# A change to a kernel

A Trainium2 kernel in Tile. Each change is traced through the code before it is run; then its result is given, and at the end why.

## The inputs

From the reference program:

~~~python
kernel_name = 'mk_conv_preact_d2_conv_nchw128_7b6f99'
~~~

The reference program's inputs, by name, type and shape:

~~~text
x: float32 [16, 128, 64, 64]
L0_conv_w_is: float32 [512, 128]
L0_conv_b_is: float32 [512]
L0_conv_w_ss: float32 [512, 128, 2]
L0_conv_b_ss: float32 [512]
L1_conv_pre_w: float32 [4, 128]
L1_conv_pre_b: float32 [4]
L1_conv_q_weights: float32 [2, 4, 3]
L1_conv_post_w: float32 [128, 4]
L1_conv_post_b: float32 [128]
~~~

## The kernel

This version passes the check below.

~~~python
import math
from contextlib import ExitStack
import numpy as np
import concourse.bass as bass
import concourse.tile as tile
from concourse import mybir
from concourse.masks import make_identity
from concourse._compat import with_exitstack
F32 = mybir.dt.float32
AF = mybir.ActivationFunctionType
ALU = mybir.AluOpType
PSUM = bass.MemoryType.PSUM
P = 128
NB = 16
NH = 64
NW = 64
SLOTS = 32
PAIRS = SLOTS // 2
NC = PAIRS * NB
RING = 40
ROWS = 4
BLOCK = ROWS * NW
CHUNK = 2 * BLOCK
EARLY = 24
LEAST = 128
AHEAD = RING - SLOTS
BAND = NW + 1
NSTEP = BAND + NW + SLOTS - 1
EPS = 1e-5
ROUND = 12582912.0
TWO_PI = float(np.nextafter(np.float32(2.0 * math.pi), np.float32(0.0)))
GO, GF, GI, GG = 0, 1, 2, 3
FUNC = {GO: AF.Sigmoid, GF: AF.Sigmoid, GI: AF.Sigmoid, GG: AF.Tanh}
ORDER = (GF, GI, GG, GO)
def constants():
    group = np.kron(np.eye(32), np.full((4, 4), 0.25))
    signs = [(1, 1 - 2 * (s >> 2 & 1), 1 - 2 * (s >> 1 & 1), 1 - 2 * (s & 1)) for s in range(8)]
    bits = np.array([[i >> (3 - w) & 1 for w in range(4)] for i in range(16)])
    expand = np.zeros((16, 16))
    angle = np.zeros((4, 16))
    shift = np.zeros((16, 1))
    for s, sg in enumerate(signs):
        for j in range(16):
            n = int(np.dot(sg, bits[j])) % 4
            expand[2 * s, j] = (1, 0, -1, 0)[n] / 8
            expand[2 * s + 1, j] = (0, 1, 0, -1)[n] / 8
        angle[:, 2 * s] = angle[:, 2 * s + 1] = np.array(sg) / 4
        shift[2 * s] = 0.25
    mask = np.kron(np.eye(8), np.ones((16, 1)))
    src = np.arange(16)
    for w in range(4):
        c, t = 8 >> w, 8 >> ((w + 2) % 4)
        src = np.array([src[i ^ t] if i & c else src[i] for i in range(16)])
    sign = np.zeros((4, 16))
    for i in range(16):
        sign[:, src[i]] = 1 - 2 * bits[i]
    wide = np.concatenate([group, np.tile(expand, (8, 1)), mask, np.tile(shift, (8, 1))], axis=1)
    four = np.concatenate([angle, np.tile(angle, (1, 8)), np.tile(sign, (1, 8))], axis=1)
    return wide.astype(np.float32), four.astype(np.float32)
@with_exitstack
def kernel_body(
    ctx: ExitStack,
    tc: tile.TileContext,
    x: bass.AP,
    w_is: bass.AP,
    b_is: bass.AP,
    w_ss: bass.AP,
    b_ss: bass.AP,
    pre_w: bass.AP,
    pre_b: bass.AP,
    q_weights: bass.AP,
    post_w: bass.AP,
    post_b: bass.AP,
    wide: bass.AP,
    four: bass.AP,
    out: bass.AP,
):
    nc = tc.nc
    xv = x.rearrange("b c h w -> b c (h w)")
    ov = out.rearrange("b c h w -> b c (h w)")
    const = ctx.enter_context(tc.tile_pool(name="const", bufs=1))
    dram = ctx.enter_context(tc.tile_pool(name="dram", bufs=1, space=bass.MemoryType.DRAM))
    ring = const.tile([P, RING // ROWS, NB, BLOCK], F32, name="ring")
    NLOW = NH - RING
    low = dram.tile([NB, P, NLOW * NW], F32, name="low")
    wide_sb = const.tile([P, 153], F32, name="wide_sb")
    group = wide_sb[:, 0:128]
    expand = wide_sb[:, 128:144]
    mask = wide_sb[:, 144:152]
    shift = wide_sb[:, 152:153]
    mean1 = const.tile([P, NB], F32, name="mean1")
    rstd1 = const.tile([P, NB], F32, name="rstd1")
    mean2 = const.tile([P, NB], F32, name="mean2")
    rstd2 = const.tile([P, NB], F32, name="rstd2")
    NG2 = NH // 4
    stats = const.tile([P, NB, NG2, 6], F32, name="stats")
    w_theta = const.tile([P, 128], F32, name="w_theta")
    w_image = const.tile([P, NB, 48], F32, name="w_image")
    b_image = const.tile([P, NB], F32, name="b_image")
    b_theta = const.tile([P, 1], F32, name="b_theta")
    w_amp = const.tile([P, 2, 128], F32, name="w_amp")
    w_out = const.tile([P, 128], F32, name="w_out")
    b_out = const.tile([P, 1], F32, name="b_out")
    def block(r):
        return (r + AHEAD if r < SLOTS else r - SLOTS) // ROWS
    def channel_stats(mv, b, n):
        nc.vector.bn_aggr(mv[:, b, :], stats[:, b, 0:n].rearrange("p g s -> p (g s)"))
    def finish_stats(pool, psum, mv, mean, rstd, which):
        ps = psum.tile([P, NB], F32, name=f"gm{which}", tag="small")
        nc.tensor.matmul(ps, lhsT=group, rhs=mv[:, :, 0], start=True, stop=True)
        nc.vector.tensor_copy(mean, ps)
        var = pool.tile([P, NB], F32, name=f"var{which}", tag="gn_var")
        nc.vector.tensor_sub(var, mv[:, :, 0], mean)
        nc.vector.tensor_mul(var, var, var)
        nc.vector.tensor_add(var, var, mv[:, :, 1])
        ps = psum.tile([P, NB], F32, name=f"gv{which}", tag="small")
        nc.tensor.matmul(ps, lhsT=group, rhs=var, start=True, stop=True)
        nc.vector.tensor_scalar_add(var, ps, EPS)
        sd = pool.tile([P, NB], F32, name=f"sd{which}", tag="gn_sd")
        nc.scalar.activation(sd, var, AF.Sqrt)
        r0 = pool.tile([P, NB], F32, name=f"r0{which}", tag="gn_r0")
        nc.vector.reciprocal(r0, sd)
        nc.vector.tensor_mul(sd, r0, r0)
        nc.vector.tensor_mul(sd, sd, var)
        nc.vector.tensor_scalar(sd, sd, -0.5, 1.5, ALU.mult, ALU.add)
        nc.vector.tensor_mul(rstd, r0, sd)
    with ExitStack() as scan:
        wpool = scan.enter_context(tc.tile_pool(name="wpool", bufs=1))
        wxT = wpool.tile([P, 512], F32, name="wxT")
        w0T = wpool.tile([P, 512], F32, name="w0T")
        w1T = wpool.tile([P, 512], F32, name="w1T")
        wsT = wpool.tile([P, 512], F32, name="wsT")
        bias = wpool.tile([P, 4], F32, name="bias")
        hinv = wpool.tile([P, NH], F32, name="hinv")
        cinv = wpool.tile([P, NH], F32, name="cinv")
        small = scan.enter_context(tc.tile_pool(name="small", bufs=2))
        gates = scan.enter_context(tc.tile_pool(name="gates", bufs=1))
        ps_small = scan.enter_context(tc.tile_pool(name="ps_small", bufs=1, space=PSUM))
        def inv_step(j):
            ps = ps_small.tile([P, 4], F32, name=f"inv_ps{j}", tag="small")
            for g in range(4):
                nc.tensor.matmul(
                    ps[:, g : g + 1],
                    lhsT=wsT[:, g * 128 : (g + 1) * 128],
                    rhs=hinv[:, j : j + 1],
                    start=True,
                    stop=True,
                )
            yield
            ac = small.tile([P, 4], F32, name=f"inv_a{j}", tag="inv_a")
            for g in ORDER:
                nc.scalar.activation(
                    ac[:, g : g + 1], ps[:, g : g + 1], FUNC[g], bias=bias[:, g : g + 1]
                )
            yield
            ig = small.tile([P, 2], F32, name=f"inv_i{j}", tag="inv_i")
            nc.gpsimd.tensor_mul(ig[:, 0:1], ac[:, GF : GF + 1], cinv[:, j : j + 1])
            nc.gpsimd.tensor_mul(ig[:, 1:2], ac[:, GI : GI + 1], ac[:, GG : GG + 1])
            nc.gpsimd.tensor_add(cinv[:, j + 1 : j + 2], ig[:, 0:1], ig[:, 1:2])
            th = small.tile([P, 1], F32, name=f"inv_t{j}", tag="inv_t")
            nc.scalar.activation(th, cinv[:, j + 1 : j + 2], AF.Tanh)
            yield
            nc.gpsimd.tensor_mul(hinv[:, j + 1 : j + 2], th, ac[:, GO : GO + 1])
        with ExitStack() as prep:
            pp = prep.enter_context(tc.tile_pool(name="prep", bufs=1))
            rest_pool = prep.enter_context(tc.tile_pool(name="rest", bufs=6))
            ps_prep = prep.enter_context(tc.tile_pool(name="ps_prep", bufs=2, space=PSUM))
            wx_n = pp.tile([P, 4, P], F32, name="wx_n")
            ws_n = pp.tile([P, 4, 2 * P], F32, name="ws_n")
            nc.scalar.dma_start(out=wx_n, in_=w_is.rearrange("(g o) c -> o g c", o=P))
            nc.scalar.dma_start(out=ws_n, in_=w_ss.rearrange("(g o) c k -> o g (c k)", o=P))
            b0 = pp.tile([P, 4], F32, name="b0")
            b1 = pp.tile([P, 4], F32, name="b1")
            nc.scalar.dma_start(out=b0, in_=b_is.rearrange("(g o) -> o g", o=P))
            nc.scalar.dma_start(out=b1, in_=b_ss.rearrange("(g o) -> o g", o=P))
            nc.scalar.dma_start(out=wide_sb, in_=wide)
            four_sb = pp.tile([4, 272], F32, name="four_sb")
            nc.scalar.dma_start(out=four_sb, in_=four)
            qw = pp.tile([P, 24], F32, name="qw")
            nc.scalar.dma_start(
                out=qw, in_=q_weights.rearrange("l w a -> (l w a)").partition_broadcast(P)
            )
            prew = pp.tile([4, P], F32, name="prew")
            preb = pp.tile([4, 1], F32, name="preb")
            postT = pp.tile([4, P], F32, name="postT")
            nc.scalar.dma_start(out=prew, in_=pre_w)
            nc.scalar.dma_start(out=preb, in_=pre_b.rearrange("(w one) -> w one", one=1))
            nc.scalar.dma_start(out=postT, in_=post_w.rearrange("o w -> w o"))
            nc.scalar.dma_start(out=b_out, in_=post_b.rearrange("(o one) -> o one", one=1))
            ident = pp.tile([P, P], F32, name="ident")
            make_identity(nc, ident)
            for g in range(4):
                for n, (dst, src) in enumerate(
                    ((wxT, wx_n[:, g, :]), (w0T, ws_n[:, g, 0::2]), (w1T, ws_n[:, g, 1::2]))
                ):
                    tp = ps_prep.tile([P, P], F32, name=f"tp{g}_{n}", tag="tp")
                    nc.tensor.transpose(tp, src, ident)
                    nc.scalar.copy(dst[:, g * 128 : (g + 1) * 128], tp)
            nc.vector.tensor_add(wsT, w0T, w1T)
            nc.vector.tensor_add(bias, b0, b1)
            nc.vector.memset(hinv[:, 0:1], 0.0)
            nc.vector.memset(cinv[:, 0:1], 0.0)
            q3 = qw.rearrange("p (n a) -> p a n", a=3)
            ang = pp.tile([P, 2, 3, 8], F32, name="ang")
            nc.vector.tensor_add(ang[:, 1, 0, :], q3[:, 0, :], q3[:, 2, :])
            nc.vector.tensor_sub(ang[:, 1, 1, :], q3[:, 0, :], q3[:, 2, :])
            nc.vector.tensor_copy(ang[:, 1, 2, :], q3[:, 1, :])
            nc.vector.tensor_scalar(
                ang[:, 0], ang[:, 1], 1.0 / (4.0 * math.pi), 0.25, ALU.mult, ALU.add
            )
            nc.vector.tensor_scalar_mul(ang[:, 1], ang[:, 1], 1.0 / (4.0 * math.pi))
            rnd = pp.tile([P, 2, 3, 8], F32, name="rnd")
            nc.vector.tensor_scalar(rnd, ang, ROUND, ROUND, ALU.add, ALU.subtract)
            nc.vector.tensor_sub(ang, ang, rnd)
            trig = pp.tile([P, 2, 3, 8], F32, name="trig")
            nc.scalar.activation(trig, ang, AF.Sin, scale=TWO_PI)
            co = gates.tile([P, 8, 8], F32, name="co")
            nc.vector.tensor_mul(co[:, 0], trig[:, 0, 0, :], trig[:, 0, 2, :])
            nc.vector.tensor_mul(co[:, 1], trig[:, 1, 0, :], trig[:, 0, 2, :])
            nc.vector.tensor_mul(co[:, 2], trig[:, 0, 1, :], trig[:, 1, 2, :])
            nc.vector.tensor_mul(co[:, 3], trig[:, 1, 1, :], trig[:, 1, 2, :])
            nc.vector.tensor_scalar_mul(co[:, 4:8], co[:, 0:4], -1.0)
            tp = ps_prep.tile([P, 16], F32, name="wt_ps", tag="tp")
            nc.tensor.matmul(tp, lhsT=prew, rhs=four_sb[:, 0:16], start=True, stop=True)
            nc.gpsimd.memset(w_image, 0.0)
            for j in range(8):
                nc.scalar.copy(w_theta[:, 16 * j : 16 * j + 16], tp)
            tp = ps_prep.tile([P, 1], F32, name="bt_ps", tag="tp")
            nc.tensor.matmul(tp, lhsT=four_sb[:, 16:144], rhs=preb, start=True, stop=True)
            nc.vector.tensor_add(b_theta, tp, shift)
            tp = ps_prep.tile([P, P], F32, name="wo_ps", tag="tp")
            nc.tensor.matmul(tp, lhsT=four_sb[:, 144:272], rhs=postT, start=True, stop=True)
            nc.scalar.copy(w_out, tp)
            cur = gates.tile([P, 2, 16], F32, name="amp_in")
            nc.vector.tensor_copy(cur[:, 0], expand)
            nc.vector.memset(cur[:, 1], 0.0)
            def rotate(s, l, w):
                d = gates.tile([P, 2, 16], F32, name=f"amp{l}{w}", tag=f"amp{w % 2}")
                n = 4 * l + w
                A, B, D, E, _nA, nB, nD, nE = (co[:, i, n : n + 1] for i in range(8))
                sv = s.rearrange("p c (h q l) -> p c h q l", q=2, l=8 >> w)
                dv = d.rearrange("p c (h q l) -> p c h q l", q=2, l=8 >> w)
                sm = s.rearrange("p c (h q l) -> p (c h) q l", q=2, l=8 >> w)
                dm = d.rearrange("p c (h q l) -> p (c h) q l", q=2, l=8 >> w)
                nc.vector.tensor_scalar_mul(d, s, A)
                def add(to, by, of):
                    nc.vector.scalar_tensor_tensor(to, of, by, to, ALU.mult, ALU.add)
                add(dm[:, :, 0], nD, sm[:, :, 1])
                add(dm[:, :, 1], D, sm[:, :, 0])
                for q in range(2):
                    add(dv[:, 0, :, q], (B, nB)[q], sv[:, 1, :, q])
                    add(dv[:, 1, :, q], (nB, B)[q], sv[:, 0, :, q])
                    add(dv[:, 0, :, q], E, sv[:, 1, :, 1 - q])
                    add(dv[:, 1, :, q], nE, sv[:, 0, :, 1 - q])
                return d
            def cnot(s, c, t):
                d = gates.tile([P, 2, 16], F32, name=f"cnot{c}", tag=f"amp{c % 2}")
                for ri in range(2):
                    sv = s[:, ri].rearrange("p (a b c d) -> p a b c d", a=2, b=2, c=2)
                    dv = d[:, ri].rearrange("p (a b c d) -> p a b c d", a=2, b=2, c=2)
                    def at(v, cv, tv):
                        k = [slice(None)] * 5
                        k[1 + c] = cv
                        if tv is not None:
                            k[1 + t] = tv
                        return v[tuple(k)]
                    nc.vector.tensor_copy(at(dv, 0, None), at(sv, 0, None))
                    nc.vector.tensor_copy(at(dv, 1, 0), at(sv, 1, 1))
                    nc.vector.tensor_copy(at(dv, 1, 1), at(sv, 1, 0))
                return d
            def circuit(cur):
                for w in range(4):
                    cur = rotate(cur, 0, w)
                    yield
                for w in range(4):
                    cur = cnot(cur, w, (w + 1) % 4)
                    yield
                for w in range(4):
                    cur = rotate(cur, 1, w)
                    yield
                flat = cur.rearrange("p c a -> p (c a)")
                for g in range(8):
                    nc.vector.tensor_scalar_mul(
                        w_amp[:, g // 4, 32 * (g % 4) : 32 * (g % 4) + 32], flat, mask[:, g : g + 1]
                    )
                yield
            steps = circuit(cur)
            mv1 = pp.tile([P, NB, 2], F32, name="mv1")
            done = 0
            for b in range(NB):
                n = SLOTS * NW
                for k0, k1, at in ((AHEAD // ROWS, RING // ROWS, 0), (0, AHEAD // ROWS, n)):
                    nc.sync.dma_start(
                        out=ring[:, k0:k1, b, :],
                        in_=xv[b, :, at : at + (k1 - k0) * BLOCK].rearrange("c (k n) -> c k n", n=BLOCK),
                    )
                of = [ring[:, k : k + 2, b, :] for k in range(0, RING // ROWS, 2)]
                for k in range(RING * NW, NH * NW, CHUNK):
                    rest = rest_pool.tile([P, CHUNK], F32, name=f"rest{b}_{k}", tag="rest")
                    nc.sync.dma_start(out=rest, in_=xv[b, :, k : k + CHUNK])
                    of.append(rest)
                for k, v in enumerate(of):
                    nc.vector.bn_stats(stats[:, b, k, :], v)
                channel_stats(mv1, b, len(of))
                while done * NB < EARLY * (b + 1):
                    for _ in inv_step(done):
                        pass
                    done += 1
            finish_stats(pp, ps_small, mv1, mean1, rstd1, 1)
        work = scan.enter_context(tc.tile_pool(name="work", bufs=1))
        ps_gate = scan.enter_context(tc.tile_pool(name="ps_gate", bufs=7, space=PSUM))
        hst = [work.tile([P, 2, NC], F32, name=f"hst{i}") for i in range(2)]
        cst = work.tile([P, 2, NC], F32, name="cst")
        xns = [work.tile([P, 2, NC], F32, name=f"xn{i}") for i in range(2)]
        dst = [work.tile([P, 2, NC], F32, name=f"diff{i}") for i in range(2)]
        edge = work.tile([P, NW, NB], F32, name="edge")
        none = work.tile([P, NB], F32, name="none")
        nc.gpsimd.memset(none, 0.0)
        for v in (*hst, cst, *xns, *dst):
            nc.gpsimd.memset(v, 0.0)
        origin = ring[:, 0, 0, 0:1]
        def active(t):
            return max(0, t - BAND - NW + 1), min(t + 1, SLOTS)
        def columns(t):
            lo, hi = active(t)
            return lo // 2 * NB, (hi + 1) // 2 * NB
        def wide(t):
            a, b = columns(t)
            a, b = max(0, min(a, b - LEAST)), max(b, min(NC, a + LEAST))
            return a, b
        def diagonal(t, band, q, j0, j1):
            j = j0
            while j < j1:
                odd = (j + AHEAD // 2 * (1 - band)) % 2
                n = 1 if odd or j + 1 == j1 else (j1 - j) // 2 * 2
                r = 2 * j + q + AHEAD * (1 - band)
                at = r // ROWS * NB * BLOCK + r % ROWS * NW + t - BAND * band - 2 * j - q
                dims = [[BLOCK, NB]]
                if n > 1:
                    dims = [[NB * BLOCK - ROWS, n // 2], [2 * NW - 2, 2]] + dims
                yield j, n, bass.AP(origin.tensor, origin.offset + at, [list(origin.ap[0])] + dims)
                j += n
        def slots(t, band):
            return max(0, t - BAND * band - NW + 1), min(SLOTS, t - BAND * band + 1)
        def over(v, n):
            if n == 1:
                return v
            return v.unsqueeze(1).unsqueeze(1).to_broadcast([P, n // 2, 2, NB])
        def by_pairs(v, q, j, n):
            v = v[:, q, j * NB : (j + n) * NB]
            return v if n == 1 else v.rearrange("p (k h i) -> p k h i", h=2, i=NB)
        def normalised(t):
            xn = xns[t % 2]
            for band in range(2):
                s0, s1 = slots(t, band)
                j0, j1 = max(0, s0 - 1 + s0 % 2) // 2, (s1 + 1) // 2
                for j, n, x0 in diagonal(t, band, 0, j0, j1):
                    nc.gpsimd.tensor_sub(by_pairs(xn, 0, j, n), x0, over(mean1, n))
                j0, j1 = s0 // 2, s1 // 2
                uppers = diagonal(t, band, 0, j0, j1)
                for (j, n, lower), (_, _, upper) in zip(diagonal(t, band, 1, j0, j1), uppers):
                    nc.gpsimd.tensor_sub(by_pairs(xn, 1, j, n), lower, upper)
            a, b = columns(t)
            v = xn[:, :, a:b].rearrange("p q (j i) -> p q j i", i=NB)
            n = (b - a) // NB
            r = rstd1.unsqueeze(1).unsqueeze(1).to_broadcast([P, 2, n, NB])
            nc.gpsimd.tensor_mul(v, v, r)
        def gate_ps(t):
            a, b = wide(t)
            ps = {}
            for g in ORDER:
                ps[g] = ps_gate.tile([P, 2, NC], F32, name=f"ps{t}_{g}", tag="gate")
                nc.tensor.matmul(
                    ps[g][:, :, a:b],
                    lhsT=wxT[:, g * 128 : (g + 1) * 128],
                    rhs=xns[t % 2][:, :, a:b],
                    start=True,
                    stop=True,
                )
            return ps
        def one_slot(v, s):
            j = s // 2 * NB
            return v[:, s % 2, j : j + NB]
        def begin(copy, v, s, of, r):
            copy(one_slot(v, s), of[:, r : r + 1].to_broadcast([P, NB]))
        def differences(t, now, diff):
            a, b = columns(t)
            nc.vector.tensor_sub(diff[:, 1, a:b], now[:, 1, a:b], now[:, 0, a:b])
            if a == 0:
                above = edge[:, t - BAND, :] if BAND <= t < BAND + NW else none
                nc.gpsimd.tensor_sub(diff[:, 0, 0:NB], above, now[:, 0, 0:NB])
            a1 = max(a, NB)
            if a1 < b:
                nc.gpsimd.tensor_sub(diff[:, 0, a1:b], now[:, 1, a1 - NB : b - NB], now[:, 0, a1:b])
        def residual(t, new):
            for band in range(2):
                s0, s1 = slots(t, band)
                for q in range(2):
                    j0, j1 = (s0 + 1 - q) // 2, (s1 + 1 - q) // 2
                    for j, n, x1 in diagonal(t, band, q, j0, j1):
                        nc.gpsimd.tensor_add(x1, x1, by_pairs(new, q, j, n))
            for g in range(NG2):
                if t == 4 * g + 3 + (NW - 1 if 4 * g < SLOTS else BAND + NW - 1 - SLOTS):
                    waiting.extend((g, i) for i in range(NB))
                    if 4 * g < NLOW:
                        nc.sync.dma_start(
                            out=low[:, :, 4 * g * NW : (4 * g + 4) * NW].rearrange("b c n -> c b n"),
                            in_=ring[:, block(4 * g)],
                        )
        def statistics(n):
            for _ in range(min(len(waiting), n)):
                g, i = waiting.pop(0)
                q = block(4 * g)
                nc.vector.bn_stats(stats[:, i, g, :], ring[:, q, i, :])
                if i == NB - 1 and 4 * g < NLOW:
                    nc.sync.dma_start(
                        out=ring[:, q],
                        in_=xv[:, :, (RING + 4 * g) * NW : (RING + 4 * g + 4) * NW].rearrange(
                            "b c n -> c b n"
                        ),
                    )
        def step(t, ps):
            a, b = columns(t)
            a0, b0 = wide(t)
            now, new, diff = hst[t % 2], hst[(t + 1) % 2], dst[t % 2]
            inv = inv_step(EARLY + t) if t < NH - 1 - EARLY else iter(())
            def product(g, half, w, rhs):
                nc.tensor.matmul(
                    ps[g][:, half, a0:b0],
                    lhsT=w[:, g * 128 : (g + 1) * 128],
                    rhs=rhs[:, a0:b0],
                    start=False,
                    stop=True,
                    skip_group_check=True,
                )
            def add(g):
                v = ps[g][:, 1, a:b]
                nc.vector.tensor_add(v, v, both[g][:, a:b])
            def activate(g):
                to = act[GG] if g == GG else ps[g]
                nc.scalar.activation(
                    to[:, :, a:b], ps[g][:, :, a:b], FUNC[g], bias=bias[:, g : g + 1]
                )
            differences(t, now, diff)
            for g in ORDER:
                product(g, 0, wsT, now[:, 0])
            next(inv, None)
            if t > SLOTS:
                next(steps, None)
            statistics(6)
            if t:
                residual(t - 1, now)
            if t + 2 < NSTEP:
                normalised(t + 2)
            both = {}
            for g in ORDER:
                both[g] = work.tile([P, NC], F32, name=f"both{t}_{g}", tag=f"both{g}")
                nc.scalar.copy(both[g][:, a:b], ps[g][:, 0, a:b])
            act = {g: ps[g] for g in ORDER}
            act[GG] = work.tile([P, 2, NC], F32, name=f"g{t}", tag="g")
            for g in (GF, GI):
                product(g, 1, w1T, diff[:, 1])
            for g in (GF, GI):
                product(g, 0, w0T, diff[:, 0])
            for g in (GG, GO):
                product(g, 1, w1T, diff[:, 1])
                product(g, 0, w0T, diff[:, 0])
            add(GF)
            activate(GF)
            add(GI)
            activate(GI)
            next(inv, None)
            add(GG)
            activate(GG)
            c = cst[:, :, a:b]
            nc.vector.tensor_mul(c, c, act[GF][:, :, a:b])
            add(GO)
            activate(GO)
            next(inv, None)
            later = gate_ps(t + 1) if t + 1 < NSTEP else None
            ig = act[GI][:, :, a:b]
            nc.vector.tensor_mul(ig, ig, act[GG][:, :, a:b])
            th = act[GG]
            for q in range(2):
                nc.vector.tensor_add(c[:, q], c[:, q], ig[:, q])
                nc.scalar.activation(th[:, q, a:b], c[:, q], AF.Tanh)
            fresh = [
                (s, SLOTS * band + s)
                for band in range(2)
                for s in [t + 1 - BAND * band]
                if 0 <= s < SLOTS
            ]
            for q in range(2):
                nc.vector.tensor_mul(new[:, q, a:b], th[:, q, a:b], act[GO][:, q, a:b])
                for s, r in fresh:
                    if s % 2 == q:
                        begin(nc.vector.tensor_copy, new, s, hinv, r)
                        begin(nc.scalar.copy, cst, s, cinv, r)
            next(inv, None)
            if SLOTS - 1 <= t < SLOTS - 1 + NW:
                nc.gpsimd.tensor_copy(edge[:, t - SLOTS + 1, :], one_slot(new, SLOTS - 1))
            return later
        waiting = []
        begin(nc.gpsimd.tensor_copy, hst[0], 0, hinv, 0)
        begin(nc.gpsimd.tensor_copy, cst, 0, cinv, 0)
        with tc.manual_schedule():
            normalised(0)
            normalised(1)
            ps = gate_ps(0)
            for t in range(NSTEP):
                ps = step(t, ps)
            residual(NSTEP - 1, hst[NSTEP % 2])
        for g, i in waiting:
            nc.vector.bn_stats(stats[:, i, g, :], ring[:, block(4 * g), i, :])
        mv2 = small.tile([P, NB, 2], F32, name="mv2")
        for b in range(NB):
            channel_stats(mv2, b, NG2)
        finish_stats(small, ps_small, mv2, mean2, rstd2, 2)
        nc.vector.tensor_mul(
            w_image[:, :, 16:32],
            w_theta[:, 0:16].unsqueeze(1).to_broadcast([P, NB, 16]),
            rstd2.unsqueeze(2).to_broadcast([P, NB, 16]),
        )
        mr = small.tile([P, NB], F32, name="mr", tag="gn_var")
        nc.vector.tensor_mul(mr, mean2, rstd2)
        ps = ps_small.tile([P, NB], F32, name="mr_ps", tag="small")
        nc.tensor.matmul(ps, lhsT=w_theta, rhs=mr, start=True, stop=True)
        nc.vector.tensor_sub(b_image, b_theta.to_broadcast([P, NB]), ps)
    lowp = ctx.enter_context(tc.tile_pool(name="lowp", bufs=3))
    trp = ctx.enter_context(tc.tile_pool(name="trp", bufs=2))
    ps_t = ctx.enter_context(tc.tile_pool(name="ps_t", bufs=2, space=PSUM))
    ps_a = ctx.enter_context(tc.tile_pool(name="ps_a", bufs=1, space=PSUM))
    ps_o = ctx.enter_context(tc.tile_pool(name="ps_o", bufs=1, space=PSUM))
    def image(b):
        lt = lowp.tile([P, NLOW * NW], F32, name=f"low{b}", tag="low")
        nc.gpsimd.dma_start(out=lt, in_=low[b])
        at = [lt[:, 512 * k : 512 * k + 512] for k in range(NLOW // 8)]
        for k in range(NLOW // 8, 8):
            q = block(8 * k)
            at.append(ring[:, q : q + 2, b, :])
        return lt, at
    def angles(b, at):
        th = ps_t.tile([P, 512], F32, name=f"theta{b}", tag="theta")
        for h in range(2):
            for j in (2, 3, 1, 0):
                nc.tensor.matmul(
                    th[32 * j : 32 * j + 32, :],
                    lhsT=w_image[:, b, 16 - 16 * h : 48 - 16 * h],
                    rhs=at[2 * j + h],
                    start=(h == 0),
                    stop=(h == 1),
                    tile_position=(0, 32 * j),
                )
        y = trp.tile([P, 512], F32, name=f"y{b}", tag="y")
        nc.scalar.activation(y, th, AF.Identity, bias=b_image[:, b : b + 1])
        r = trp.tile([P, 512], F32, name=f"r{b}", tag="r")
        nc.vector.tensor_scalar(r, y, ROUND, ROUND, ALU.add, ALU.subtract)
        nc.vector.tensor_sub(y, y, r)
        nc.scalar.activation(y, y, AF.Sin, scale=TWO_PI)
        return y
    def squares(b, tr):
        sq = []
        for h in range(2):
            am = ps_a.tile([P, 512], F32, name=f"am{b}_{h}", tag=f"am{h}")
            nc.tensor.matmul(am, lhsT=w_amp[:, h, :], rhs=tr, start=True, stop=True)
            s = trp.tile([P, 512], F32, name=f"sq{b}_{h}", tag=f"sq{h}")
            nc.scalar.activation(s, am, AF.Square)
            sq.append(s)
        return sq
    def finish(b, lt, at, sq):
        for h in range(2):
            po = [ps_o.tile([P, 512], F32, name=f"po{b}_{h}_{j}", tag=f"po{j}") for j in range(4)]
            for j in range(4):
                k = 32 * j
                nc.tensor.matmul(
                    po[j],
                    lhsT=w_out[k : k + 32, :],
                    rhs=sq[h][k : k + 32, :],
                    start=True,
                    stop=True,
                    tile_position=(k, 0),
                )
            for j in range(4):
                x1 = at[4 * h + j]
                y = po[j]
                if len(x1.shape) == 3:
                    y = y.rearrange("p (k n) -> p k n", n=BLOCK)
                nc.vector.scalar_tensor_tensor(x1, y, b_out, x1, ALU.add, ALU.add)
        nc.sync.dma_start(out=ov[b, :, 0 : NLOW * NW], in_=lt)
        for r0, r1 in ((NLOW, SLOTS), (SLOTS, NH)):
            q = block(r0)
            nc.sync.dma_start(
                out=ov[b, :, r0 * NW : r1 * NW].rearrange("c (k n) -> c k n", n=BLOCK),
                in_=ring[:, q : q + (r1 - r0) // ROWS, b, :],
            )
    before = None
    for b in range(NB):
        lt, at = image(b)
        tr = angles(b, at)
        if before is not None:
            finish(*before)
        before = (b, lt, at, squares(b, tr))
    finish(*before)
_INS = [
    "x",
    "L0_conv_w_is",
    "L0_conv_b_is",
    "L0_conv_w_ss",
    "L0_conv_b_ss",
    "L1_conv_pre_w",
    "L1_conv_pre_b",
    "L1_conv_q_weights",
    "L1_conv_post_w",
    "L1_conv_post_b",
]
def kernel(**inputs):
    import concourse.bacc as _bacc
    from concourse.bass_utils import run_bass_kernel_spmd as _run
    nc = _bacc.Bacc("TRN2", target_bir_lowering=False, num_devices=1)
    arrays, args = {}, []
    wide, four = constants()
    given = [(name, np.ascontiguousarray(inputs[name])) for name in _INS]
    for name, a in given + [("wide", wide), ("four", four)]:
        arrays[f"in_{name}_dram"] = a
        args.append(
            nc.dram_tensor(
                f"in_{name}_dram", a.shape, mybir.dt.from_np(a.dtype), kind="ExternalInput"
            ).ap()
        )
    args.append(nc.dram_tensor("out_0_dram", (NB, P, NH, NW), F32, kind="ExternalOutput").ap())
    with tile.TileContext(nc) as tc:
        kernel_body(tc, *args)
    r = _run(nc, [arrays], core_ids=[0])
    return r.results[0]["out_0_dram"]
~~~

## The check

Each version is built for the chip and then run in the instruction-level simulator with its race detector on. The run must end, and the outputs must be finite and agree with the reference within bounds. A version can fail by a data race, a semaphore race, a deadlock, NaN or inf, wrong values, a read of memory that it has not written, or a refusal by the build. The simulator fills memory that was never written with NaN and refuses most reads of bytes that still belong to an earlier tile. Tile gives a tile its slot at its first write; tiles of one tag take their slots in the order in which the code first writes them, while other ready work may be reordered; a deadlock over slots is found when the kernel is built. The race detector takes semaphore waits and drains, with what follows from them, as order. Queue order serves between TensorE's matmuls and transposes, except in the row-tile case below; on another engine it does not order a compute instruction's write after an earlier compute instruction's read, whatever the distance. It also counts as data races, when nothing orders them, two engines on one PSUM bank and 32-partition quadrant, reads included; two matmuls from different row tiles of one tiling mode into one bank and quadrant; and two Pool instructions in which different Q7 cores both read or both write the same 16 partitions, the cores being counted from each operand's start partition. A wait on an engine's compute instruction covers its earlier compute instructions. Most reads of SBUF or PSUM bytes last written under another tensor's name are refused, padding included.

## Change 1, to the kernel above

~~~diff
--- before.py
+++ after.py
@@ -124,6 +124,7 @@
         nc.vector.tensor_mul(sd, sd, var)
         nc.vector.tensor_scalar(sd, sd, -0.5, 1.5, ALU.mult, ALU.add)
         nc.vector.tensor_mul(rstd, r0, sd)
+    small = ctx.enter_context(tc.tile_pool(name="small", bufs=2))
     with ExitStack() as scan:
         wpool = scan.enter_context(tc.tile_pool(name="wpool", bufs=1))
         wxT = wpool.tile([P, 512], F32, name="wxT")
@@ -133,7 +134,12 @@
         bias = wpool.tile([P, 4], F32, name="bias")
         hinv = wpool.tile([P, NH], F32, name="hinv")
         cinv = wpool.tile([P, NH], F32, name="cinv")
-        small = scan.enter_context(tc.tile_pool(name="small", bufs=2))
+        state = scan.enter_context(tc.tile_pool(name="state", bufs=1))
+        hst = [state.tile([P, 2, NC], F32, name=f"hst{i}") for i in range(2)]
+        xns = [state.tile([P, 2, NC], F32, name=f"xn{i}") for i in range(2)]
+        none = state.tile([P, NB], F32, name="none")
+        for v in (*hst, *xns, none):
+            nc.gpsimd.memset(v, 0.0)
         gates = scan.enter_context(tc.tile_pool(name="gates", bufs=1))
         ps_small = scan.enter_context(tc.tile_pool(name="ps_small", bufs=1, space=PSUM))
         def inv_step(j):
@@ -163,7 +169,7 @@
             nc.gpsimd.tensor_mul(hinv[:, j + 1 : j + 2], th, ac[:, GO : GO + 1])
         with ExitStack() as prep:
             pp = prep.enter_context(tc.tile_pool(name="prep", bufs=1))
-            rest_pool = prep.enter_context(tc.tile_pool(name="rest", bufs=6))
+            rest_pool = prep.enter_context(tc.tile_pool(name="rest", bufs=4))
             ps_prep = prep.enter_context(tc.tile_pool(name="ps_prep", bufs=2, space=PSUM))
             wx_n = pp.tile([P, 4, P], F32, name="wx_n")
             ws_n = pp.tile([P, 4, 2 * P], F32, name="ws_n")
@@ -243,15 +249,18 @@
                 sm = s.rearrange("p c (h q l) -> p (c h) q l", q=2, l=8 >> w)
                 dm = d.rearrange("p c (h q l) -> p (c h) q l", q=2, l=8 >> w)
                 nc.vector.tensor_scalar_mul(d, s, A)
-                def add(to, by, of):
+                yield
+                terms = [(dm[:, :, 0], nD, sm[:, :, 1]), (dm[:, :, 1], D, sm[:, :, 0])]
+                for q in range(2):
+                    terms += [
+                        (dv[:, 0, :, q], (B, nB)[q], sv[:, 1, :, q]),
+                        (dv[:, 1, :, q], (nB, B)[q], sv[:, 0, :, q]),
+                        (dv[:, 0, :, q], E, sv[:, 1, :, 1 - q]),
+                        (dv[:, 1, :, q], nE, sv[:, 0, :, 1 - q]),
+                    ]
+                for to, by, of in terms:
                     nc.vector.scalar_tensor_tensor(to, of, by, to, ALU.mult, ALU.add)
-                add(dm[:, :, 0], nD, sm[:, :, 1])
-                add(dm[:, :, 1], D, sm[:, :, 0])
-                for q in range(2):
-                    add(dv[:, 0, :, q], (B, nB)[q], sv[:, 1, :, q])
-                    add(dv[:, 1, :, q], (nB, B)[q], sv[:, 0, :, q])
-                    add(dv[:, 0, :, q], E, sv[:, 1, :, 1 - q])
-                    add(dv[:, 1, :, q], nE, sv[:, 0, :, 1 - q])
+                    yield
                 return d
             def cnot(s, c, t):
                 d = gates.tile([P, 2, 16], F32, name=f"cnot{c}", tag=f"amp{c % 2}")
@@ -264,26 +273,23 @@
                         if tv is not None:
                             k[1 + t] = tv
                         return v[tuple(k)]
-                    nc.vector.tensor_copy(at(dv, 0, None), at(sv, 0, None))
-                    nc.vector.tensor_copy(at(dv, 1, 0), at(sv, 1, 1))
-                    nc.vector.tensor_copy(at(dv, 1, 1), at(sv, 1, 0))
+                    for to, of in (((0, None), (0, None)), ((1, 0), (1, 1)), ((1, 1), (1, 0))):
+                        nc.vector.tensor_copy(at(dv, *to), at(sv, *of))
+                        yield
                 return d
             def circuit(cur):
                 for w in range(4):
-                    cur = rotate(cur, 0, w)
-                    yield
+                    cur = yield from rotate(cur, 0, w)
                 for w in range(4):
-                    cur = cnot(cur, w, (w + 1) % 4)
-                    yield
+                    cur = yield from cnot(cur, w, (w + 1) % 4)
                 for w in range(4):
-                    cur = rotate(cur, 1, w)
-                    yield
+                    cur = yield from rotate(cur, 1, w)
                 flat = cur.rearrange("p c a -> p (c a)")
                 for g in range(8):
                     nc.vector.tensor_scalar_mul(
                         w_amp[:, g // 4, 32 * (g % 4) : 32 * (g % 4) + 32], flat, mask[:, g : g + 1]
                     )
-                yield
+                    yield
             steps = circuit(cur)
             mv1 = pp.tile([P, NB, 2], F32, name="mv1")
             done = 0
@@ -302,32 +308,28 @@
                 for k, v in enumerate(of):
                     nc.vector.bn_stats(stats[:, b, k, :], v)
                 channel_stats(mv1, b, len(of))
-                while done * NB < EARLY * (b + 1):
+                while b < NB - 1 and done * (NB - 1) < EARLY * (b + 1):
                     for _ in inv_step(done):
                         pass
                     done += 1
             finish_stats(pp, ps_small, mv1, mean1, rstd1, 1)
         work = scan.enter_context(tc.tile_pool(name="work", bufs=1))
         ps_gate = scan.enter_context(tc.tile_pool(name="ps_gate", bufs=7, space=PSUM))
-        hst = [work.tile([P, 2, NC], F32, name=f"hst{i}") for i in range(2)]
         cst = work.tile([P, 2, NC], F32, name="cst")
-        xns = [work.tile([P, 2, NC], F32, name=f"xn{i}") for i in range(2)]
         dst = [work.tile([P, 2, NC], F32, name=f"diff{i}") for i in range(2)]
         edge = work.tile([P, NW, NB], F32, name="edge")
-        none = work.tile([P, NB], F32, name="none")
-        nc.gpsimd.memset(none, 0.0)
-        for v in (*hst, cst, *xns, *dst):
-            nc.gpsimd.memset(v, 0.0)
+        for v in dst:
+            nc.vector.memset(v[:, :, 0:LEAST], 0.0)
+        nc.vector.memset(cst, 0.0)
         origin = ring[:, 0, 0, 0:1]
         def active(t):
             return max(0, t - BAND - NW + 1), min(t + 1, SLOTS)
         def columns(t):
             lo, hi = active(t)
             return lo // 2 * NB, (hi + 1) // 2 * NB
-        def wide(t):
+        def wide(t, least=LEAST):
             a, b = columns(t)
-            a, b = max(0, min(a, b - LEAST)), max(b, min(NC, a + LEAST))
-            return a, b
+            return max(0, min(a, b - least)), max(b, min(NC, a + least))
         def diagonal(t, band, q, j0, j1):
             j = j0
             while j < j1:
@@ -366,7 +368,7 @@
             r = rstd1.unsqueeze(1).unsqueeze(1).to_broadcast([P, 2, n, NB])
             nc.gpsimd.tensor_mul(v, v, r)
         def gate_ps(t):
-            a, b = wide(t)
+            a, b = wide(t, LEAST // 2)
             ps = {}
             for g in ORDER:
                 ps[g] = ps_gate.tile([P, 2, NC], F32, name=f"ps{t}_{g}", tag="gate")
@@ -446,7 +448,8 @@
                 product(g, 0, wsT, now[:, 0])
             next(inv, None)
             if t > SLOTS:
-                next(steps, None)
+                for _ in range(3):
+                    next(steps, None)
             statistics(6)
             if t:
                 residual(t - 1, now)
@@ -456,6 +459,7 @@
             for g in ORDER:
                 both[g] = work.tile([P, NC], F32, name=f"both{t}_{g}", tag=f"both{g}")
                 nc.scalar.copy(both[g][:, a:b], ps[g][:, 0, a:b])
+            next(inv, None)
             act = {g: ps[g] for g in ORDER}
             act[GG] = work.tile([P, 2, NC], F32, name=f"g{t}", tag="g")
             for g in (GF, GI):
@@ -469,7 +473,6 @@
             activate(GF)
             add(GI)
             activate(GI)
-            next(inv, None)
             add(GG)
             activate(GG)
             c = cst[:, :, a:b]
@@ -526,81 +529,94 @@
         ps = ps_small.tile([P, NB], F32, name="mr_ps", tag="small")
         nc.tensor.matmul(ps, lhsT=w_theta, rhs=mr, start=True, stop=True)
         nc.vector.tensor_sub(b_image, b_theta.to_broadcast([P, NB]), ps)
-    lowp = ctx.enter_context(tc.tile_pool(name="lowp", bufs=3))
+    lowp = ctx.enter_context(tc.tile_pool(name="lowp", bufs=11))
     trp = ctx.enter_context(tc.tile_pool(name="trp", bufs=2))
     ps_t = ctx.enter_context(tc.tile_pool(name="ps_t", bufs=2, space=PSUM))
     ps_a = ctx.enter_context(tc.tile_pool(name="ps_a", bufs=1, space=PSUM))
     ps_o = ctx.enter_context(tc.tile_pool(name="ps_o", bufs=1, space=PSUM))
-    def image(b):
-        lt = lowp.tile([P, NLOW * NW], F32, name=f"low{b}", tag="low")
-        nc.gpsimd.dma_start(out=lt, in_=low[b])
-        at = [lt[:, 512 * k : 512 * k + 512] for k in range(NLOW // 8)]
-        for k in range(NLOW // 8, 8):
-            q = block(8 * k)
-            at.append(ring[:, q : q + 2, b, :])
-        return lt, at
-    def angles(b, at):
-        th = ps_t.tile([P, 512], F32, name=f"theta{b}", tag="theta")
+    NT = NLOW * NW // CHUNK
+    x1s, turns, sqs = {}, {}, {}
+    def load(b):
+        x1s[b] = []
+        for k in range(NT):
+            lt = lowp.tile([P, CHUNK], F32, name=f"low{b}_{k}", tag="low")
+            nc.gpsimd.dma_start(out=lt, in_=low[b, :, k * CHUNK : (k + 1) * CHUNK])
+            x1s[b].append(lt)
+        for r in range(NLOW, NH, 2 * ROWS):
+            q = block(r)
+            x1s[b].append(ring[:, q : q + 2, b, :])
+    def angles(b):
+        th = ps_t.tile([P, CHUNK], F32, name=f"theta{b}", tag="theta")
         for h in range(2):
             for j in (2, 3, 1, 0):
                 nc.tensor.matmul(
                     th[32 * j : 32 * j + 32, :],
                     lhsT=w_image[:, b, 16 - 16 * h : 48 - 16 * h],
-                    rhs=at[2 * j + h],
+                    rhs=x1s[b][2 * j + h],
                     start=(h == 0),
                     stop=(h == 1),
                     tile_position=(0, 32 * j),
                 )
-        y = trp.tile([P, 512], F32, name=f"y{b}", tag="y")
+        y = trp.tile([P, CHUNK], F32, name=f"y{b}", tag="y")
         nc.scalar.activation(y, th, AF.Identity, bias=b_image[:, b : b + 1])
-        r = trp.tile([P, 512], F32, name=f"r{b}", tag="r")
-        nc.vector.tensor_scalar(r, y, ROUND, ROUND, ALU.add, ALU.subtract)
-        nc.vector.tensor_sub(y, y, r)
+        nc.vector.tensor_scalar(th, y, ROUND, ROUND, ALU.add, ALU.subtract)
+        nc.vector.tensor_sub(y, y, th)
         nc.scalar.activation(y, y, AF.Sin, scale=TWO_PI)
-        return y
-    def squares(b, tr):
-        sq = []
+        turns[b] = y
+    def squares(b):
+        sqs[b] = []
         for h in range(2):
-            am = ps_a.tile([P, 512], F32, name=f"am{b}_{h}", tag=f"am{h}")
-            nc.tensor.matmul(am, lhsT=w_amp[:, h, :], rhs=tr, start=True, stop=True)
-            s = trp.tile([P, 512], F32, name=f"sq{b}_{h}", tag=f"sq{h}")
+            am = ps_a.tile([P, CHUNK], F32, name=f"am{b}_{h}", tag=f"am{h}")
+            nc.tensor.matmul(am, lhsT=w_amp[:, h, :], rhs=turns[b], start=True, stop=True)
+            s = trp.tile([P, CHUNK], F32, name=f"sq{b}_{h}", tag=f"sq{h}")
             nc.scalar.activation(s, am, AF.Square)
-            sq.append(s)
-        return sq
-    def finish(b, lt, at, sq):
-        for h in range(2):
-            po = [ps_o.tile([P, 512], F32, name=f"po{b}_{h}_{j}", tag=f"po{j}") for j in range(4)]
-            for j in range(4):
-                k = 32 * j
-                nc.tensor.matmul(
-                    po[j],
-                    lhsT=w_out[k : k + 32, :],
-                    rhs=sq[h][k : k + 32, :],
-                    start=True,
-                    stop=True,
-                    tile_position=(k, 0),
-                )
-            for j in range(4):
-                x1 = at[4 * h + j]
-                y = po[j]
-                if len(x1.shape) == 3:
-                    y = y.rearrange("p (k n) -> p k n", n=BLOCK)
-                nc.vector.scalar_tensor_tensor(x1, y, b_out, x1, ALU.add, ALU.add)
-        nc.sync.dma_start(out=ov[b, :, 0 : NLOW * NW], in_=lt)
-        for r0, r1 in ((NLOW, SLOTS), (SLOTS, NH)):
+            sqs[b].append(s)
+    def outputs(b, h):
+        po = [ps_o.tile([P, CHUNK], F32, name=f"po{b}_{h}_{j}", tag=f"po{j}") for j in range(4)]
+        for j in range(4):
+            k = 32 * j
+            nc.tensor.matmul(
+                po[j],
+                lhsT=w_out[k : k + 32, :],
+                rhs=sqs[b][h][k : k + 32, :],
+                start=True,
+                stop=True,
+                tile_position=(k, 0),
+            )
+        return po
+    def finish(b, h, po):
+        for j in range(4):
+            k = 4 * h + j
+            x1 = x1s[b][k]
+            y = po[j]
+            if k >= NT:
+                y = y.rearrange("p (k n) -> p k n", n=BLOCK)
+            nc.vector.scalar_tensor_tensor(x1, y, b_out, x1, ALU.add, ALU.add)
+            if k < NT:
+                nc.sync.dma_start(out=ov[b, :, k * CHUNK : (k + 1) * CHUNK], in_=x1)
+        for r0, r1 in (((NLOW, SLOTS),), ((SLOTS, NH),))[h]:
             q = block(r0)
             nc.sync.dma_start(
                 out=ov[b, :, r0 * NW : r1 * NW].rearrange("c (k n) -> c k n", n=BLOCK),
                 in_=ring[:, q : q + (r1 - r0) // ROWS, b, :],
             )
-    before = None
-    for b in range(NB):
-        lt, at = image(b)
-        tr = angles(b, at)
-        if before is not None:
-            finish(*before)
-        before = (b, lt, at, squares(b, tr))
-    finish(*before)
+    with tc.manual_schedule():
+        for b in range(3):
+            load(b)
+        angles(0)
+        angles(1)
+        squares(0)
+        for b in range(NB):
+            if b + 3 < NB:
+                load(b + 3)
+            po = outputs(b, 0)
+            finish(b, 0, po)
+            if b + 2 < NB:
+                angles(b + 2)
+            po = outputs(b, 1)
+            if b + 1 < NB:
+                squares(b + 1)
+            finish(b, 1, po)
 _INS = [
     "x",
     "L0_conv_w_is",
~~~

### Trace

1. Hunks in order.
- `small` moves from `scan` to `ctx` and lives to the kernel's end.
- New pool `state` holds `hst`, `xns` and `none`, zeroed on GpSimd before prep.
- `rest` goes from 6 to 4 buffers.
- `rotate`, `cnot` and `circuit` yield after every instruction.
- The early `inv_step` loop skips `b = 15` and divides by `NB - 1`.
- `dst` is zeroed only on columns `0:LEAST`; `cst` is zeroed on VectorE.
- `wide` takes `least`; `gate_ps` uses `LEAST // 2` = 64, while `step` keeps `wide(t)` = 128.
- `next(steps)` runs three times per step.
- The second `next(inv)` moves up, behind the `both` copies.
- Tail: `lowp` has 11 buffers of `[P, 512]`, `r` is replaced by PSUM `th`, and `load`, `angles`, `squares`, `outputs`, `finish` run under `tc.manual_schedule()`.

2. SBUF in prep, bytes per partition. `ring` is 10 × 16 × 256 × 4 = 163840. The rest of `const` is about 12.3 KiB. `wpool` is about 8.5 KiB. `state` adds 4 × 2048 + 64 = 8256. `rest` drops from 12288 to 8192. `pp` is about 10 KiB and `gates` under 1 KiB. The total is near 208 KiB, about 4160 bytes above the passing version. In bytes, each tile padded to 32: `const` 163840 + 640 + 256 + 6144 + 512 + 3072 + 64 + 32 + 1024 + 512 + 32 = 176128. `wpool` 8192 + 32 + 512 = 8736. `state` 8256, `rest` 8192. `pp` 2048 + 4096 + 64 + 1088 + 96 + 512 + 32 + 512 + 512 + 576 + 128 + 192 = 9856. `gates` 256 + 3 × 128 = 640. `small` 2 × (96 + 128 + 192) = 832. Sum 212640. The Trainium skill, "SBUF — State Buffer", gives about 208 KiB usable, 212992 bytes. It fits by a thin margin.

3. SBUF in the tail: 176128 + 832 + 11 × 2048 (22528) + `trp` 3 tags × 2 × 2048 (12288) = 211776, under 212992. During the scan the tiles only moved between pools.

4. Early loop. At `b = 0`: `done * 15 < 24` gives done 0, 1, ending at 2. At `b = 14`: `done * 15 < 360` ends at 24 = `EARLY`. Columns 0..24 of `hinv` are written, and step 0 continues with `inv_step(24)`.

5. Circuit count: 8 rotations × 11 yields = 88, 4 cnots × 6 = 24, 8 for `w_amp`, total 120. `NSTEP` = 65 + 64 + 31 = 160, so t = 33..159 gives 127 × 3 = 381 calls. `w_amp` is complete at t = 72. The tags `amp0` and `amp1` still alternate, so a destination never takes its source's slot.

6. `inv` still gets four `next` calls per step, in order: matmul, activations, cell update, `hinv` write. Only the second moved, and each read follows its write.

7. `dst` coverage. `product` reads `diff[:, half, a0:b0]`, and `differences` writes `a:b`. For t < 16, b ≤ 128 and the range is 0:128, zeroed. From t = 16, b > 128 and `b0 = b`, all written: `[:, 1, a:b]`, `[:, 0, 0:16]`, `[:, 0, 16:b]`. At t = 16, b = 144 goes into `dst[0]`; at t = 17, b = 144 goes into `dst[1]`. Late steps read 128:256, written since t = 30 and 31. No unwritten byte of `dst` is read.

8. `gate_ps` narrower than `product`. At t = 0, `columns` is (0, 16). `wide(0, 64)` is (0, 64) and `wide(0)` is (0, 128). The `start=True` matmul writes `ps[g][:, :, 0:64]`, bank columns 0..63 and 256..319. Then `product(g, 0, wsT, now[:, 0])` writes 0:128 with `start=False`. Does it add onto stale data at 64..127? The Trainium skill, "PSUM — Partial Sum Buffer", states that a first matmul clears the written-bits of the whole 2 KiB bank on the quadrants it writes, and that a later matmul overwrites where the bit is clear. The tile is 512 fp32, one bank, and M = 128 covers four quadrants. Columns 64..127 are overwritten by the first product and added to by `w0T`; columns 320..383 are overwritten by the `w1T` product. Nothing old is read.

9. Does the narrow range cover `a:b`? `wide` returns a start ≤ a and an end ≥ b for any `least`. At t = 7: (0, 64) exactly. At t = 8: (0, 80). At t = 159: lo = 31, columns (240, 256), narrow (192, 256), products (128, 256). The readers `add`, `activate`, the `both` copy and the multiplies use only `a:b`, so the extra columns are never consumed.

10. `th` as scratch. `tensor_scalar(th, y, ...)` writes fp32 into PSUM from SBUF, a legal 4-byte write. `tensor_sub(y, y, th)` has one PSUM input. The ScalarE read of `th` produces `y`, which the VectorE write reads, so the two engines are ordered on the bank. The next use of the slot starts with `start=(h == 0)` per quadrant. PSUM banks: 2 + 2 + 4 = 8.

11. Slots of `low`, 11 buffers, 3 tiles per image. `load(0..2)` takes 9. At loop `b = 0`, `load(3)` asks for three more: `low3_0` and `low3_1` take slots 10 and 11, and `low3_2` is the twelfth. It needs a release of `low0_0`, whose last accessors are `angles(0)`, the `scalar_tensor_tensor` in `finish(0, 0)` and the `nc.sync.dma_start` store. Those last two are written after `load(3)` in program order. Is there a cycle? The DMA sits on the GpSimd queue, and the tail has no other GpSimd work. `outputs(0, 0)` (TensorE), `finish(0, 0)` (VectorE, SP) need `sqs[0]` and `x1s[0]`, all earlier. `low3_2` is first read in `angles(3)`, at `b = 1`. As a dependency graph there is no cycle: GpSimd blocks, the other engines free the slot. Every trip to `b = 12` repeats it: after `finish(b-1, 0)` images b..b+2 hold 9, and `load(b+3)` asks for 12. The body of `manual_schedule` is not printed. If it keeps order per engine, this resolves; if it places instructions in one strict order, the twelfth tile has no slot and the build reports a deadlock.

12. Other tail tags. `y` has 2 buffers: `angles(b+2)` takes the slot of `y{b}`, last read in `squares(b)`, earlier. `sq0`, `sq1`: `squares(b+1)` takes the slots of image b-1, finished. `po{j}` has 1 buffer: `outputs(b, 1)` follows `finish(b, 0)`, and `outputs(b+1, 0)` follows `finish(b, 1)`. Each row tile has its own bank.

13. Stores. `h = 0` updates k = 0..3; k = 3 is r = 24, `block` = 8, blocks 8:10, stored as rows 24..32. `h = 1` updates r = 32..56, blocks 0..8, stored as rows 32..64. `finish(b)` changes `x1s[b]` after `angles(b)` has read it.

14. Weighing. No certain fault follows from the printed lines. The riskiest new access is the `start=False` product on columns outside the narrowed `gate_ps`, closed by `start=True` clearing the bank's bits. Two risks remain open: the twelfth `low` tile against 11 slots, where the printed queues form no cycle, and the thin margin in prep. The forecast is a pass.

Verdict before the run: it passes the check (chance of passing: 62 in 100).

### Result

The version passed the check. It also gave the right result on a Trainium2 chip.

## Why change 1 passed

A near version read memory that it had not written, or went out of bounds:

~~~text
RuntimeError: Attempt to read data for sbuf tensor cst_926 (id: 171) accessed memory that's potentially conflicting with
  - wx_n_116 (line 174, id: 32)
~~~

From that version to this one:

~~~diff
--- before.py
+++ after.py
@@ -321,4 +321,5 @@
         for v in dst:
             nc.vector.memset(v[:, :, 0:LEAST], 0.0)
+        nc.vector.memset(cst, 0.0)
         origin = ring[:, 0, 0, 0:1]
         def active(t):
~~~

The version holds because each new or moved tile is written under its own name before its first read. The weakest place is `cst`. The earlier kernel zeroed it in `for v in (*hst, cst, *xns, *dst)`. The change splits that loop, and `nc.vector.memset(cst, 0.0)` takes over.

At t = 0 `columns` gives (0, 16), so `nc.vector.tensor_mul(c, c, act[GF][:, :, a:b])` reads both halves of `cst[:, :, 0:16]`. Before the loop, `begin(nc.gpsimd.tensor_copy, cst, 0, cinv, 0)` writes slot 0 alone, which is `cst[:, 0, 0:16]`. Slot 1 is begun only at the end of that step. The gap recurs at each even t up to 30.

The near version lacks the memset. `work` opens after `prep` closes, and the message shows `cst_926` on bytes of `wx_n_116`, a tile of `pp`. It names no instruction; the read is likely that multiply at t = 0, on `cst[:, 1, 0:16]`.

The deciding rule is the check's, and the message shows it applied: most reads of bytes last written under another tensor's name are refused. By the code, `begin` later overwrites that slot in `cst` and `new`, so harm on a chip is doubtful (not run).

The trace in hindsight. The forecast was right. It passed over the line that the near version shows to matter: step 1 lists the `cst` memset, and no step tests the reads of `cst`. Steps 7 to 9 decided the forecast by closing the partial zeroing of `dst` and the narrowed `gate_ps`. The "about 12.3 KiB" in step 2 is off: its own byte count gives 12288 bytes, which is 12 KiB. Step 11 rested on the unprinted `manual_schedule`, and step 2 on an assumed 32-byte padding and an approximate limit. The result settles both doubts of step 14: the twelfth `low` tile did not deadlock the build, and prep fitted in SBUF.

To carry over. When a change splits a loop that zeroes several tiles, follow each tile to its first read and compare the range read with the range written under its name, above all in a pool opened after another closed. Here the read covers both slots of a pair while only one has been begun.
